# A change to a kernel

A Trainium2 kernel in Tile. Each change is traced through the code before it is run; then its result is given, and at the end why.

## The inputs

From the reference program:

~~~python
kernel_name = 'mk_cond_seq_d4_seqx_r2_1ec00c'
~~~

The reference program's inputs, by name, type and shape:

~~~text
x: float32 [8, 512, 512]
condB_dt: float32 [8]
itok_B_34_63: int32 [8]
fside_Bx16xSxS_0: float32 [8, 16, 512, 512]
itok_B_0_7: int32 [8]
condB_safetyscore: float32 [8]
mask_Bx1xSxS_bk0: bool [8, 1, 512, 512]
L0_cond_A_grid: float32 [2, 512, 512]
L0_cond_B_grid: float32 [3, 512, 512]
L1_cond_W_ada: float32 [512, 1024]
L1_cond_b_ada: float32 [1024]
L1_cond_Wq: float32 [512, 512]
L1_cond_bq: float32 [512]
L1_cond_Wk: float32 [512, 512]
L1_cond_bk: float32 [512]
L1_cond_Wv: float32 [512, 512]
L1_cond_bv: float32 [512]
L1_cond_Wo: float32 [512, 512]
L1_cond_bo: float32 [512]
L1_cond_W1: float32 [512, 2048]
L1_cond_b1: float32 [2048]
L1_cond_W2: float32 [2048, 512]
L1_cond_b2: float32 [512]
L1_cond_g2: float32 [512]
L1_cond_beta2: float32 [512]
L2_cond_Wi: float32 [8, 512, 2048]
L2_cond_bi: float32 [8, 2048]
L2_cond_Wo: float32 [8, 2048, 512]
L2_cond_bo: float32 [8, 512]
L2_cond_gamma: float32 [8, 512]
L2_cond_beta: float32 [8, 512]
L3_cond_U: float32 [512, 32]
L3_cond_V: float32 [512, 32]
L3_cond_safety_bias: float32 [512]
L3_cond_gate_w1: float32 [128, 512]
L3_cond_gate_b1: float32 [128]
L3_cond_gate_w2: float32 [1, 128]
L3_cond_gate_b2: float32 [1]
L3_cond_resp_w: float32 [512, 32]
L3_cond_resp_b: float32 [512]
~~~

## The kernel

This version passes the check below. Parts that the changes do not touch are left out, as marked.

~~~python
import math
from contextlib import ExitStack
import numpy as np
import concourse.bass as bass
import concourse.tile as tile
from concourse import mybir
from concourse.masks import make_identity
from concourse._compat import with_exitstack
F32 = mybir.dt.float32
BF16 = mybir.dt.bfloat16
I32 = mybir.dt.int32
U8 = mybir.dt.uint8
AF = mybir.ActivationFunctionType
ALU = mybir.AluOpType
AX = mybir.AxisListType
PSUM = bass.MemoryType.PSUM
NB = 8
S = 512
D = 512
P = 128
R = 4
NH = 16
HD = 32
FF = 2048
NJ = FF // P
KC = D // P
RK = 32
NEG = -1.0e30
QSCALE = 1.0 / math.sqrt(HD)
LN_EPS = 1e-5
LN_EPS2 = 1e-12
GS_EPS = 1e-8
@with_exitstack
def fused_kernel(ctx: ExitStack, tc: tile.TileContext, a: dict):
    nc = tc.nc
    const = ctx.enter_context(tc.tile_pool(name="const", bufs=1))
    small = ctx.enter_context(tc.tile_pool(name="small", bufs=4))
    xp = ctx.enter_context(tc.tile_pool(name="xp", bufs=1))
    ident = const.tile([P, P], F32, name="ident")
    make_identity(nc, ident)
    mhalf = const.tile([P, R], F32, name="mhalf")
    nc.gpsimd.memset(mhalf, -0.5)
    phalf = const.tile([P, 1], F32, name="phalf")
    nc.gpsimd.memset(phalf, 0.5)
    sc1 = const.tile([P, KC, NB], F32, name="sc1")
    shift = const.tile([P, KC, NB], F32, name="shift")
    eidx = const.tile([1, NB], I32, name="eidx")
    nc.sync.dma_start(eidx, a["eidx"][None, :])
    sigs = const.tile([P, NB], F32, name="sigs")
    nc.sync.dma_start(sigs, a["safety"][None, :].to_broadcast([P, NB]))
    nc.scalar.activation(sigs, sigs, AF.Sigmoid)
    def x_home(b):
        return xp.tile([P, R, D], F32, name=f"x{b}", tag=f"x{b % 4}", bufs=1)
    xt = {b: x_home(b) for b in range(2)}
    def rstd_of(var, eps, n, tag, pin):
        v = small.tile([P, n], F32, name=f"{tag}_v", tag=f"{tag}_v")
        pin(nc.vector.tensor_scalar(v, var, eps, None, ALU.add))
        r = small.tile([P, n], F32, name=f"{tag}_r", tag=f"{tag}_r")
        pin(nc.gpsimd.tensor_tensor(r, v, mhalf[:, :n], ALU.pow))
        return r
    def layernorm(dst, src, eps, tag, pin=lambda i: i):
        n = len(src)
        st = small.tile([P, n, 6], F32, name=f"{tag}_st", tag=f"{tag}_st")
        mv = small.tile([P, n, 2], F32, name=f"{tag}_mv", tag=f"{tag}_mv")
# ... lines 65 to 67 left out
        rs = rstd_of(mv[:, :, 1], eps, n, tag, pin)
# ... lines 69 to 74 left out
    with tc.tile_pool(name="emb", bufs=1) as ep, tc.tile_pool(name="emb_ps", bufs=1, space=PSUM) as eps_:
        wada = ep.tile([P, KC, 2 * D], F32, name="wada")
        nc.sync.dma_start(wada, a["W_ada"].rearrange("(k p) m -> p k m", p=P))
        ti = ep.tile([P, NB], I32, name="ti")
        nc.scalar.dma_start(ti, a["tok"][None, :].to_broadcast([P, NB]))
        freq = ep.tile([P, 2], F32, name="freq")
        nc.scalar.dma_start(freq, a["c_freq"])
        bada = ep.tile([P, 2 * KC], F32, name="bada")
        nc.scalar.dma_start(bada, a["b_ada"])
        tf = ep.tile([P, NB], F32, name="tf")
        nc.vector.tensor_copy(tf, ti)
        nc.vector.tensor_scalar(tf, tf, 40.0, None, ALU.mult)
        ang = ep.tile([P, 2, NB], F32, name="ang")
        for c in range(2):
            nc.vector.tensor_scalar(ang[:, c, :], tf, freq[:, c : c + 1], None, ALU.mult)
        kk = ep.tile([P, 2, NB], F32, name="kk")
# ... lines 91 to 100 left out
        sc = ep.tile([P, KC, NB], F32, name="sc")
        nc.scalar.activation(sc[:, 0:2, :], ang, AF.Sin)
        neg = ep.tile([P, 2, NB], F32, name="neg")
# ... lines 104 to 108 left out
        pe = eps_.tile([P, 2 * KC, NB], F32, name="pe")
# ... lines 110 to 118 left out
    dram = ctx.enter_context(tc.tile_pool(name="x1_dram", bufs=1, space=bass.MemoryType.DRAM))
    grid = grid_stage(tc, a, const, small, dram, xt, layernorm, ident)
    io = ctx.enter_context(tc.tile_pool(name="io", bufs=1))
    g2 = const.tile([P, 2, KC], F32, name="g2")
    nc.scalar.dma_start(g2[:, 0, :], a["g2"])
    nc.scalar.dma_start(g2[:, 1, :], a["beta2"])
    b1 = const.tile([P, NJ], F32, name="b1")
    nc.scalar.dma_start(b1, a["b1"])
    wl3 = const.tile([P, KC, RK], F32, name="wl3")
    x1d = [dram.tile([P, R, D], F32, name=f"x1d_{b}") for b in range(NB)]
# ... lines 129 to 132 left out
def w8(pool, name):
    return pool.tile([P, KC, D], F32, name=name, tag="w8", bufs=4)
def load_w1(nc, t, a, g):
    nc.sync.dma_start(t, a["W1"].rearrange("(k p) f -> p k f", p=P)[:, :, g * D : (g + 1) * D])
def load_w2(nc, t, a, g):
    nc.sync.dma_start(t, a["W2"][g * D : (g + 1) * D, :].rearrange("(j p) d -> p j d", p=P))
def grid_stage(tc, a, const, small, dram, xt, layernorm, ident):
    nc = tc.nc
    with ExitStack() as ctx:
        cp = ctx.enter_context(tc.tile_pool(name="coef", bufs=1))
        nident = cp.tile([P, P], F32, name="nident")
        nc.gpsimd.tensor_scalar_mul(nident, ident, -1.0)
        ce = cp.tile([P, R, D], F32, name="ce")
        cg = cp.tile([P, R, D], F32, name="cg")
        cc = cp.tile([P, R, D], F32, name="cc")
        ca = cp.tile([P, R, D], F32, name="ca")
        cb = cp.tile([P, R, D], F32, name="cb")
        b2 = cp.tile([P, R + 2, D], F32, name="b2")
        gw = cp.tile([P, 16], F32, name="gw")
        nc.scalar.dma_start(gw, a["c_ghost"].to_broadcast([P, 16]))
        dth = const.tile([P, NB], F32, name="dth")
        nc.scalar.dma_start(dth, a["dt"][None, :].to_broadcast([P, NB]))
        nc.vector.tensor_scalar(dth, dth, 0.5, None, ALU.mult)
        xe = cp.tile([2 * NB, D], F32, name="xe")
        def load_halo(t, src):
            nc.sync.dma_start(t[:, 1 : R + 1, :], src.rearrange("(p r) j -> p r j", r=R))
            nc.gpsimd.dma_start(
                t[1:P, 0, :], src[0 : S - R, :].rearrange("(p r) j -> p r j", r=R)[:, R - 1, :]
            )
            nc.gpsimd.dma_start(
                t[0 : P - 1, R + 1, :], src[R:S, :].rearrange("(p r) j -> p r j", r=R)[:, 0, :]
            )
            nc.scalar.dma_start(t[0:1, 0, :], src[0:1, :])
            nc.scalar.dma_start(t[P - 1 : P, R + 1, :], src[S - 1 : S, :])
        def ghost_q(q, rows, tag):
            n = q.shape[0]
            d = small.tile([n, rows, 2], F32, name=f"{tag}_d", tag=f"{tag}_d")
            nc.vector.tensor_tensor(d, q[:, :, 1:513:511], q[:, :, 2:512:509], ALU.subtract)
            nc.vector.scalar_tensor_tensor(
                q[:, :, 0:514:513], d, 3.0, q[:, :, 3:511:507], ALU.mult, ALU.add
            )
        def ghost_ab(ga, gb, rows, tag):
            n = ga.shape[0]
            t = small.tile([n, 2, rows, 8], F32, name=f"{tag}_g", tag=f"{tag}_g")
# ... lines 177 to 189 left out
        with tc.tile_pool(name="raw", bufs=1) as rp:
            a0 = rp.tile([P, R + 2, D], F32, name="a0")
            b0 = rp.tile([P, R + 2, D], F32, name="b0")
            a1 = rp.tile([P, R, D], F32, name="a1")
            b1 = rp.tile([P, R, D], F32, name="b1")
# ... lines 195 to 207 left out
        for n, t in (("e", ce), ("g", cg), ("c", cc), ("a", ca), ("b", cb), ("q", b2)):
            rows = t.shape[1]
            coefs[n] = dram.tile([P, rows, D], F32, name=f"coef_{n}")
            nc.gpsimd.dma_start(coefs[n], t)
        gab = const.tile([P, R, 2, 4], F32, name="gab")
        tab = small.tile([P, R, 4], F32, name="tab", tag="tab", bufs=1)
# ... lines 214 to 219 left out
        gte = const.tile([P, R + 2, 2, 3], F32, name="gte")
# ... lines 221 to 225 left out
        with tc.tile_pool(name="edge", bufs=1) as gp:
            n = 2 * NB
            fe = gp.tile([n, 4, D], F32, name="fe")
            nc.sync.dma_start(fe, a["edge_f"])
            ec = gp.tile([n, 12, D], F32, name="ec")
# ... lines 231 to 235 left out
            sgn = gp.tile([n, 1], F32, name="sgn")
            nc.scalar.dma_start(sgn, a["c_sign"])
            dte = gp.tile([n, 1], F32, name="dte")
# ... lines 239 to 241 left out
            q = gp.tile([n, 3, 514], F32, name="qe")
            nc.vector.tensor_tensor(q[:, :, 1:513], ec[:, 7:10, :], fe[:, 0:3, :], ALU.mult)
            ghost_q(q, 3, "qe")
            t = gp.tile([n, 3, D], F32, name="te")
            nc.vector.tensor_tensor(t, q[:, :, 2:514], q[:, :, 0:512], ALU.subtract)
            pp = gp.tile([n, 3, D], F32, name="pp")
            nc.vector.tensor_tensor(pp, ec[:, 0:3, :], fe[:, 0:3, :], ALU.mult)
            nc.vector.scalar_tensor_tensor(pp, t, -0.5, pp, ALU.mult, ALU.add)
            rr = gp.tile([n, 4, D], F32, name="rr")
            nc.vector.tensor_tensor(rr, ec[:, 3:7, :], fe, ALU.mult)
            acc = gp.tile([n, D], F32, name="acc")
# ... lines 253 to 258 left out
            ga = gp.tile([n, 1, 513], F32, name="gae")
            gb = gp.tile([n, 1, 513], F32, name="gbe")
            s1 = gp.tile([n, D], F32, name="s1")
# ... lines 262 to 272 left out
            xed = dram.tile([2 * NB, D], F32, name="xed")
            nc.gpsimd.dma_start(xed, xe)
        wp = ctx.enter_context(tc.tile_pool(name="l0", bufs=1))
        ps = ctx.enter_context(tc.tile_pool(name="l0_ps", bufs=2, space=PSUM))
        for b in xt:
            f = wp.tile([P, R + 2, D], F32, name=f"f_{b}", tag="f", bufs=2)
            load_halo(f, a["x"][b])
            fc = f[:, 1 : R + 1, :]
            acc = [ps.tile([P, D], F32, name=f"l0_{b}_{r}", tag=f"l0_{r}") for r in range(R)]
            def add(w, rows, first=False, last=False):
                for r in range(R):
                    nc.tensor.matmul(acc[r], lhsT=w, rhs=rows(r), start=first, stop=last)
            q = wp.tile([P, R + 2, 514], F32, name=f"q_{b}", tag="q")
            nc.vector.tensor_tensor(q[:, :, 1:513], b2, f, ALU.mult)
            ghost_q(q, R + 2, "q")
            t = wp.tile([P, R + 2, D], F32, name=f"t_{b}", tag="t")
# ... lines 289 to 293 left out
            ):
                e = wp.tile([P, R, D], F32, name=f"e_{b}_{k}", tag="e", bufs=2)
                nc.vector.tensor_tensor(e, coef, rows, ALU.mult)
                add(ident, lambda r: e[:, r, :])
            ga = wp.tile([P, R, 513], F32, name=f"ga_{b}", tag="ga")
            gb = wp.tile([P, R, 513], F32, name=f"gb_{b}", tag="gb")
# ... lines 300 to 317 left out
):
    nc = tc.nc
    with ExitStack() as ctx:
        wp = ctx.enter_context(tc.tile_pool(name="aw", bufs=1))
        pp = ctx.enter_context(tc.tile_pool(name="ap", bufs=2))
        ps = ctx.enter_context(tc.tile_pool(name="a_ps", bufs=1, space=PSUM))
        pin = tc.keep_in_program_order
        def mm(out, lhsT, rhs, start, stop):
            pin(nc.tensor.matmul(out, lhsT=lhsT, rhs=rhs, start=start, stop=stop))
        def tp(out, src):
            pin(nc.tensor.transpose(out, src, ident))
        w = {}
# ... lines 330 to 332 left out
        bqk = wp.tile([P, 2, KC], F32, name="bqk")
        nc.scalar.dma_start(bqk[:, 0, :], a["bq"])
        nc.scalar.dma_start(bqk[:, 1, :], a["bk"])
        bvc = wp.tile([P, KC], F32, name="bvc")
        nc.scalar.dma_start(bvc, a["bv"].rearrange("(k p) -> p k", p=P))
        bo = wp.tile([P, D], F32, name="bo")
        nc.scalar.dma_start(bo, a["bo"][None, :].to_broadcast([P, D]))
        bvr = io.tile([P, KC, P], F32, name="bvr", tag="v0", bufs=2)
        nc.vector.tensor_copy(bvr, bvc[:, :, None].to_broadcast([P, KC, P]))
        pb = ps.tile([P, D], F32, name="pb", tag="m")
# ... lines 343 to 346 left out
        def load_mask(b, r):
            mu = pp.tile([P, S], U8, name=f"mu_{b}_{r}", tag="mu", bufs=2)
            nc.sync.dma_start(mu, a["mask"][b, 0].rearrange("(p r) k -> r p k", r=R)[r])
            m = pp.tile([P, S], BF16, name=f"mk_{b}_{r}", tag=f"mk{r}", bufs=1)
            pin(nc.scalar.activation(m, mu, AF.Copy, scale=NEG))
            mask[b, r] = m
        def x1_in(b, c):
            tr = ps.tile([P, R, P], F32, name=f"xtr_{b}_{c}", tag="tr", bufs=2)
            for r in range(R):
                tp(tr[:, r, :], xt[b][:, r, c * P : (c + 1) * P])
            t = io.tile([P, S], F32, name=f"x1_{b}_{c}", tag="x1", bufs=4)
            tv = t.rearrange("f (p r) -> f r p", r=R)
            g, h = sc1[:, c, b : b + 1], shift[:, c, b : b + 1]
            if c % 2 == 0:
                pin(nc.scalar.activation(tv, tr, AF.Identity, bias=h, scale=g))
            else:
                pin(nc.vector.tensor_scalar(tv, tr, g, h, ALU.mult, ALU.add))
            x1s[b, c] = t
        def x1_back(b, r):
            tr = ps.tile([P, KC, P], F32, name=f"xb_{b}_{r}", tag="tr", bufs=2)
            for c in range(KC):
                tp(tr[:, c, :], x1s[b, c][:, r::R])
            pin(
                nc.vector.tensor_tensor(
                    xt[b][:, r, :], tr.rearrange("p c f -> p (c f)"), bo, ALU.add
                )
            )
        def block(out, lhsT, rhs):
            def half(h):
                for k in (2 * h, 2 * h + 1):
                    mm(out, lhsT(k), rhs(k), k == 0, k == KC - 1)
            return half
        def q_block(b, c):
            pr = ps.tile([P, S], F32, name=f"pq_{b}_{c}", tag="m")
# ... lines 381 to 385 left out
            t = pp.tile([P, S], F32, name=f"qt_{b}_{c}", tag="qt")
# ... lines 387 to 393 left out
        def k_block(b, c):
            pr = ps.tile([P, S], F32, name=f"pk_{b}_{c}", tag="m")
            half = block(
                pr, lambda k: w["Wk"][:, k, c * P : (c + 1) * P], lambda k: x1s[b, k]
            )
            yield half(0)
            yield half(1)
            t = pp.tile([P, S], F32, name=f"kt_{b}_{c}", tag="kt")
            pin(nc.scalar.activation(t, pr, AF.Identity, bias=bqk[:, 1, c : c + 1]))
            ks[b, c] = t
        def v_block(b, m):
            pr = ps.tile([P, D], F32, name=f"pv_{b}_{m}", tag="m")
            half = block(
                pr,
                lambda k: x1s[b, k][:, m * P : (m + 1) * P],
                lambda k: w["Wv"][:, k, :],
            )
            yield half(0)
            yield half(1)
            t = io.tile([P, D], F32, name=f"v_{b}_{m}", tag=f"v{m}", bufs=2)
            pin(nc.scalar.copy(t, pr))
            vs[b, m] = t
        def o_block(b, r, tag="m"):
            o = ps.tile([P, D], F32, name=f"o_{b}_{r}", tag=tag)
            half = block(
                o, lambda k: cts[b, k][:, r * P : (r + 1) * P], lambda k: w["Wo"][:, k, :]
            )
            yield half(0)
            yield half(1)
            pin(nc.vector.tensor_tensor(xt[b][:, r, :], o, xt[b][:, r, :], ALU.add))
        gs = {}
        L, M = slice(0, D - 1), slice(1, D)
        def gv(out, x, y, op):
            pin(nc.vector.tensor_tensor(out, x, y, op))
            gs["last"] = out[:, 0, 0:1] if len(out.shape) == 3 else out[:, 0:1]
        def coef(n, key, p):
            if key == "e":
                t = xt[n][:, 2 * p : 2 * p + 2, :]
            else:
                tag, bufs = ("gq", 2) if key == "q" else ("gc", 3)
                t = pp.tile([P, 2, D], F32, name=f"g{key}_{n}_{p}", tag=tag, bufs=bufs)
            nc.sync.dma_start(t, grid["coefs"][key][:, 2 * p : 2 * p + 2, :])
            gs[n, key, p] = t
        def grid_loads(n, j):
            if j == -2:
                xt[n] = x_home(n)
                f = pp.tile([P, R + 2, D], F32, name=f"gf_{n}", tag="gf", bufs=1)
                src = a["x"][n]
                nc.sync.dma_start(f[:, 1 : R + 1, :], src.rearrange("(p r) j -> p r j", r=R))
                nc.sync.dma_start(
                    f[1:P, 0, :],
                    src[0 : S - R, :].rearrange("(p r) j -> p r j", r=R)[:, R - 1, :],
                )
                nc.sync.dma_start(
                    f[0 : P - 1, R + 1, :],
                    src[R:S, :].rearrange("(p r) j -> p r j", r=R)[:, 0, :],
                )
                nc.sync.dma_start(f[0:1, 0, :], src[0:1, :])
                nc.sync.dma_start(f[P - 1 : P, R + 1, :], src[S - 1 : S, :])
                gs[n, "f"] = f
            for k, key, p in (
                (-2, "q", 0), (-2, "q", 1), (-1, "e", 0), (-1, "c", 0), (1, "g", 0), (2, "a", 0),
                (4, "b", 0), (4, "q", 2), (6, "e", 1), (7, "c", 1), (8, "g", 1), (9, "a", 1),
                (10, "b", 1),
            ):
                if j == k:
                    coef(n, key, p)
        def grid_gate(i):
            t = gs.pop("last", None)
            if t is not None:
                g = small.tile([P, 1], F32, name=f"gate_{i}", tag="gate", bufs=2)
                pin(nc.gpsimd.tensor_tensor(g, t, t, ALU.add))
        def grid_ghosts(n):
            f = gs[n, "f"]
            m1 = small.tile([P, R, 2, 4], F32, name=f"m1_{n}", tag="gm1", bufs=1)
            m2 = small.tile([P, R + 2, 2, 3], F32, name=f"m2_{n}", tag="gm2", bufs=1)
            def times(out, x, y):
                pin(nc.vector.tensor_tensor(out, x, y, ALU.mult))
# ... lines 472 to 476 left out
            e1 = small.tile([P, R, 2], F32, name=f"e1_{n}", tag="ge1", bufs=2)
            e2 = small.tile([P, R + 2, 2], F32, name=f"e2_{n}", tag="ge2", bufs=1)
# ... lines 479 to 483 left out
        def grid_op(n, op):
# ... lines 485 to 508 left out
            elif key == "x":
# ... lines 510 to 516 left out
                )
                gs["last"] = e[:, 0, 0:1]
                pin(nc.scalar.activation(e, e, AF.Relu))
                x, k = ((xt[n][0:1, 0, :], n), (xt[n][P - 1 : P, R - 1, :], NB + n))[p]
                pin(nc.scalar.dma_start(x, grid["xed"][k : k + 1, :]))
            elif key == "s":
                st = small.tile([P, 2, 6], F32, name=f"gst_{n}_{p}", tag="gst", bufs=2)
                mv = small.tile([P, 2, 2], F32, name=f"gmv_{n}_{p}", tag="gmv", bufs=2)
                rs = small.tile([P, 2], F32, name=f"grs_{n}_{p}", tag="grs", bufs=2)
                for r in range(2):
                    pin(nc.vector.bn_stats(st[:, r, :], e[:, r, :]))
                    pin(nc.vector.bn_aggr(mv[:, r, :], st[:, r, :]))
                pin(nc.vector.tensor_scalar(rs, mv[:, :, 1], LN_EPS, None, ALU.add))
                gs[n, "st"] = mv, rs
            elif key == "n":
                mv, rs = gs[n, "st"]
                sh = small.tile([P, 2], F32, name=f"gsh_{n}_{p}", tag="gsh", bufs=2)
# ... lines 534 to 543 left out
        GRID = {
# ... lines 545 to 548 left out
        def grid_sums(n, j):
            for op in GRID.get(j, "").split():
                if op == "hh":
                    grid_ghosts(n)
                else:
                    grid_op(n, op)
        def grid_pow(n, j):
            if j in (12, 15):
                rs = gs[n, "st"][1]
                pin(nc.gpsimd.tensor_tensor(rs, rs, mhalf[:, 0:2], ALU.pow))
        def grid_step(i, f):
            for n in range(2, NB):
                j = i - (16 * (n - 1) - 8)
                if -2 <= j <= 16:
                    f(n, j)
        head, h0, hT0, wi0 = {}, {}, {}, {}
        def head_load(t):
            if t == 1:
                head["x"] = w8(io, "x_0")
                nc.sync.dma_start(head["x"], x1d[0])
            if t in (3, 5, 11, 16):
                g = (3, 5, 11, 16).index(t)
                wi0[g] = xp.tile([P, KC, D], F32, name=f"w1_{g}", tag=f"x{g}", bufs=1)
                load_w1(nc, wi0[g], a, g)
        def head_stats():
            st = small.tile([P, R, 6], F32, name="h0_st", tag="h0_st", bufs=1)
            mv = small.tile([P, R, 2], F32, name="h0_mv", tag="h0_mv", bufs=1)
            for r in range(R):
                pin(nc.vector.bn_stats(st[:, r, :], head["x"][:, r, :]))
                pin(nc.vector.bn_aggr(mv[:, r, :], st[:, r, :]))
            v = small.tile([P, R], F32, name="h0_v", tag="h0_v", bufs=1)
            pin(nc.vector.tensor_scalar(v, mv[:, :, 1], LN_EPS, None, ALU.add))
            rs = small.tile([P, R], F32, name="h0_r", tag="h0_r", bufs=1)
            pin(nc.gpsimd.tensor_tensor(rs, v, mhalf, ALU.pow))
            head["mv"], head["rs"] = mv, rs
        def head_norm(r):
            mv, rs = head["mv"], head["rs"]
            h0[r] = io.tile([P, D], F32, name=f"h0_{r}", tag=f"v{r}", bufs=2)
            pin(
                nc.vector.tensor_scalar(
                    h0[r], head["x"][:, r, :], mv[:, r, 0:1], rs[:, r : r + 1],
                    ALU.subtract, ALU.mult,
                )
            )
        def head_turn(c):
            hT0[c] = io.tile([P, S], F32, name=f"hT0_{c}", tag="x1", bufs=4)
            tr = ps.tile([P, R, P], F32, name=f"h0tr_{c}", tag="tr", bufs=2)
            for r in range(R):
                tp(tr[:, r, :], h0[r][:, c * P : (c + 1) * P])
            pin(
                nc.vector.tensor_scalar(
                    hT0[c], tr.rearrange("f r p -> f (r p)"), g2[:, 0, c : c + 1],
                    g2[:, 1, c : c + 1], ALU.mult, ALU.add,
                )
            )
        def fill(b, t):
# ... lines 605 to 620 left out
            if n < NB:
                if t == 9:
                    jobs.append(x1_in(n, c) for c in range(KC))
                if t in (11, 12, 13, 14):
                    jobs.append(x1_back(n, t - 11) for _ in range(1))
                if t >= 12:
                    jobs.append(load_mask(n, t - 12) for _ in range(1))
            elif t == 8:
                jobs.append(head_stats() for _ in range(1))
            elif t == 10:
                jobs.append(head_norm(r) for r in range(R))
            elif t >= 12:
                jobs.append(head_turn(t - 12) for _ in range(1))
            for j in jobs:
                yield from j
        bias, ss, sums = {}, {}, {}
        pts, ctxs = {}, {}
        def load_bias(b, c, r):
            for u in range(2):
                hp = 2 * c + u
                bt = pp.tile([P, 2, S], F32, name=f"bt_{b}_{r}_{hp}", tag="bt", bufs=8)
                nc.sync.dma_start(
                    bt,
                    a["bias"][b, 2 * hp : 2 * hp + 2].rearrange("h (p r) k -> r p h k", r=R)[r],
                )
                bias[b, c, r, u] = bt
        def add_mask(b, c, r):
            for u in range(2):
                bt = bias[b, c, r, u]
                pin(
                    nc.gpsimd.tensor_tensor(
                        bt, bt, mask[b, r][:, None, :].to_broadcast([P, 2, S]), ALU.add
                    )
                )
        def scores(b, c, r):
            for i in range(4):
                s = ps.tile([P, S], F32, name=f"s_{b}_{c}_{r}_{i}", tag=f"s{i}")
                o = i * HD
                mm(
                    s, qs[b, c][o : o + HD, r * P : (r + 1) * P], ks[b, c][o : o + HD, :],
                    True, True,
                )
                ss[i] = s
            sums[b, c, r] = pp.tile([P, 4], F32, name=f"sums_{b}_{c}_{r}", tag="sums", bufs=8)
        def softmax(b, c, r, u):
            bt = bias[b, c, r, u]
            for i in range(2):
                h = 2 * u + i
                mn = small.tile([P, 1], F32, name=f"mn_{b}_{c}_{r}_{h}", tag=f"mn{h}")
# ... lines 670 to 680 left out
        def turned(b, c, r, u):
            bt = bias.pop((b, c, r, u))
            for i in range(2):
                h = 2 * u + i
                if r % 2 == 0:
                    pts[b, c, r // 2, h] = pp.tile(
# ... lines 687 to 689 left out
                tr = ps.tile([P, KC, P], F32, name=f"tr_{b}_{c}_{r}_{h}", tag="tr", bufs=2)
# ... lines 691 to 696 left out
        def values(b, c, g):
            if g == 0:
                ctxs[b, c] = ps.tile([P, R, P], F32, name=f"ctx_{b}_{c}", tag="ctx")
# ... lines 700 to 709 left out
        def inverse(b, c, r):
            rs = small.tile([P, 4], F32, name=f"rs_{b}_{c}_{r}", tag="rs")
            pin(nc.vector.reciprocal(rs, sums.pop((b, c, r))))
            rw = pp.tile([P, 4, HD], F32, name=f"rw_{b}_{c}_{r}", tag="rw", bufs=4)
            pin(nc.scalar.copy(rw, rs[:, :, None].to_broadcast([P, 4, HD])))
            sums["w", b, c, r] = rw
        def divide(b, c):
            rb = ps.tile([P, R, P], F32, name=f"rb_{b}_{c}", tag="tr", bufs=2)
            for r in range(R):
                tp(rb[:, r, :], sums.pop(("w", b, c, r)).rearrange("p h d -> p (h d)"))
            rbs = pp.tile([P, S], F32, name=f"rbs_{b}_{c}", tag="rbs", bufs=1)
            pin(nc.scalar.copy(rbs, rb.rearrange("f r p -> f (r p)")))
            ct = pp.tile([P, S], F32, name=f"ct_{b}_{c}", tag="ct", bufs=5)
# ... lines 723 to 727 left out
            cts[b, c] = ct
        def drain(jobs):
            for _ in jobs:
                pass
# ... lines 732 to 784 left out
def mlp_stage(tc, a, small, xp, io, x1d, ident, eidx, sigs, layernorm, phalf, wl3, g2, b1, first):
    nc = tc.nc
    H = 256
    NG = 4
    pin = tc.keep_in_program_order
    with ExitStack() as ctx:
        wp = ctx.enter_context(tc.tile_pool(name="fw", bufs=1))
        ap = ctx.enter_context(tc.tile_pool(name="fa", bufs=2))
        ps = ctx.enter_context(tc.tile_pool(name="f_ps", bufs=2, space=PSUM))
        dp = ctx.enter_context(tc.tile_pool(name="x2_dram", bufs=1, space=bass.MemoryType.DRAM))
        x2d = [dp.tile([P, R, D], F32, name=f"x2d_{b}") for b in range(NB)]
        def mm(out, lhsT, rhs, start, stop):
            pin(nc.tensor.matmul(out, lhsT=lhsT, rhs=rhs, start=start, stop=stop))
        def tp(out, src, idn=ident):
            pin(nc.tensor.transpose(out, src, idn))
        def add(out, x, y, op=ALU.add):
            pin(nc.vector.tensor_tensor(out, x, y, op))
        def gadd(out, x, y, op=ALU.add):
            pin(nc.gpsimd.tensor_tensor(out, x, y, op))
        def quad(t, i, j):
            return t[:, 2 * i : 2 * i + 2, H * j : H * j + H]
        n = 2 * RK
        sb = ap.tile([P, D], F32, name="sb", tag="gamma")
        qm = ap.tile([n, D], F32, name="qm", tag="gamma")
        nc.gpsimd.dma_start(qm[0:RK, :], a["UT"])
        nc.gpsimd.dma_start(qm[RK:n, :], a["VT"])
        below = wp.tile([n, RK], F32, name="below")
        nc.gpsimd.dma_start(below, a["c_below"])
        qbs = {}
        def square(src, other, tag):
            junk = ap.tile([n, D], F32, name=f"junk_{tag}", tag="tmp", bufs=4)
            s = small.tile([n, 1], F32, name=f"{tag}_s", tag=f"{tag}_s")
            pin(nc.vector.tensor_tensor_reduce(junk, src, other, 1.0, 0.0, ALU.mult, ALU.add, s))
            return s
        def inverse_norm(n2):
            d = small.tile([n, 1], F32, name="gs_d", tag="gs_d")
            pin(nc.gpsimd.tensor_tensor(d, n2, phalf[:n], ALU.pow))
            pin(nc.vector.tensor_scalar(d, d, GS_EPS, None, ALU.add))
            r = small.tile([n, 1], F32, name="gs_r", tag="gs_r")
            pin(nc.vector.reciprocal(r, d))
            return r
        def gs_a(i):
            qb = ap.tile([n, D], F32, name=f"qb_{i}", tag="beta", bufs=2)
            for o in (0, RK):
                pin(
                    nc.gpsimd.dma_start(
                        qb[o : o + RK, :], qm[o + i : o + i + 1, None, :].to_broadcast([1, RK, D])
                    )
                )
            qbs[i] = qb
        def gs_b(i):
            qb = qbs.pop(i)
            n2 = square(qb, qb, "gn")
            dot = square(qm, qb, "gd")
            r = inverse_norm(n2)
            al = small.tile([n, 1], F32, name=f"al_{i}", tag="gs_al")
            pin(nc.vector.tensor_scalar(al, dot, r, r, ALU.mult, ALU.mult))
            pin(nc.vector.tensor_tensor(al, al, below[:, i : i + 1], ALU.mult))
            pin(nc.vector.scalar_tensor_tensor(qm, qb, al, qm, ALU.mult, ALU.add))
            if i + 1 < RK:
                gs_a(i + 1)
        def low_rank():
            r = inverse_norm(square(qm, qm, "gn"))
            pin(nc.vector.tensor_scalar(qm, qm, r, None, ALU.mult))
            tr = ps.tile([P, KC, n], F32, name="qtr", tag="tr")
            for c in range(KC):
                tp(tr[:, c, :], qm[:, c * P : (c + 1) * P], ident[:n, :n])
            qd = ap.tile([P, KC, n], F32, name="qd", tag="beta", bufs=2)
            pin(nc.vector.tensor_copy(qd, tr))
            pg = ps.tile([RK, RK], F32, name="pg", tag="tr")
            for c in range(KC):
                mm(pg, qd[:, c, RK:n], qd[:, c, RK:n], c == 0, c == KC - 1)
            g = small.tile([RK, RK], F32, name="gram", tag="gram", bufs=1)
            pin(nc.vector.tensor_copy(g, pg))
            ph = ps.tile([RK, RK], F32, name="ph", tag="tr")
            mm(ph, g, qm[0:RK, 0:RK], True, True)
            h = small.tile([RK, RK], F32, name="hmat", tag="hmat", bufs=1)
            pin(nc.vector.tensor_copy(h, ph))
            pw = ps.tile([P, KC, RK], F32, name="pw", tag="tr")
            for c in range(KC):
                mm(pw[:, c, :], qm[0:RK, c * P : (c + 1) * P], h, True, True)
            pin(nc.vector.tensor_copy(wl3, pw))
        b2 = ap.tile([P, D], F32, name="b2row", tag="bo_e", bufs=1)
        nc.gpsimd.dma_start(b2, a["b2"][None, :].to_broadcast([P, D]))
        gw1 = wp.tile([P, KC, P], F32, name="gw1")
        nc.gpsimd.dma_start(gw1, a["gw1T"].rearrange("(k p) m -> p k m", p=P))
        gb1 = wp.tile([P, 1], F32, name="gb1")
        nc.gpsimd.dma_start(gb1, a["gb1"])
        gw2c = wp.tile([P, 1], F32, name="gw2c")
        nc.gpsimd.dma_start(gw2c, a["gw2T"])
        gw2 = wp.tile([P, P], F32, name="gw2")
        gb2 = wp.tile([P, 1], F32, name="gb2")
        nc.gpsimd.dma_start(gb2, a["gb2"][None, :].to_broadcast([P, 1]))
        rw = wp.tile([P, D], F32, name="rw")
        for r in range(R):
            nc.gpsimd.dma_start(rw[r * RK : (r + 1) * RK, :], a["respT"])
        rb = wp.tile([P, D], F32, name="rb")
        nc.gpsimd.dma_start(rb, a["resp_b"][None, :].to_broadcast([P, D]))
        nc.gpsimd.dma_start(sb, a["safety_bias"][None, :].to_broadcast([P, D]))
        ones = wp.tile([P, P], F32, name="ones")
        def constants():
            pin(nc.vector.tensor_copy(gw2, gw2c.to_broadcast([P, P])))
            add(rb, rb, sb)
            pin(nc.gpsimd.memset(ones, 0.0))
            for r in range(R):
                pin(nc.gpsimd.memset(ones[r * RK : r * RK + 1, :], 1.0))
        NQ = 2 * NB
        wis, wos, xs, bts, tbs, wss, extra = {}, {}, {}, {}, {}, {}, {}
        wis[0], xs[0], bts[0] = first
        def expert(q):
            e = nc.sync.value_load(eidx[0:1, q - NB : q - NB + 1], min_val=0, max_val=7)
            return bass.ds(e, 1)
        def load_wi(q, g):
            t = xp.tile([P, KC, D], F32, name=f"wi_{q}_{g}", tag=f"x{g}", bufs=1)
            if q < NB:
                load_w1(nc, t, a, g)
            else:
                nc.sync.dma_start(
                    t,
                    a["Wi"][expert(q), :, g * D : (g + 1) * D].rearrange(
                        "o (k p) f -> p (o k) f", p=P
                    ),
                )
            wis.setdefault(q, {})[g] = t
        def load_wo(q):
            one = expert(q) if q >= NB else None
            wos[q] = {}
            for g in range(NG):
                t = wp.tile([P, KC, D], F32, name=f"wo_{q}_{g}", tag=f"wo{g}", bufs=1)
# ... lines 914 to 923 left out
        def load_extra(q):
            one = expert(q)
            bi = ap.tile([P, NJ], F32, name=f"bi_{q}", tag="bi")
            nc.sync.dma_start(bi, a["bi"][one].rearrange("o p j -> p (o j)"))
            rows = []
            for n_, bufs in (("bo_e", 1), ("gamma", 2), ("beta", 2)):
                t = ap.tile([P, D], F32, name=f"{n_}_{q}", tag=n_, bufs=bufs)
                nc.sync.dma_start(t, a[n_][one, :].to_broadcast([P, D]))
                rows.append(t)
            cols = ap.tile([P, 2, KC], F32, name=f"cols_{q}", tag="cols")
# ... lines 934 to 938 left out
        def load_x(q):
            xs[q] = w8(io, f"x_{q}")
            nc.sync.dma_start(xs[q], x1d[q] if q < NB else x2d[q - NB])
        def add_row(q):
            row = b2 if q < NB else extra[q][1][0]
            gadd(xs[q], xs[q], row[:, None, :].to_broadcast([P, R, D]))
        hs = {}
        def norm(q):
            h = [ap.tile([P, D], F32, name=f"h_{q}_{r}", tag="tmp", bufs=4) for r in range(R)]
            layernorm(h, [xs[q][:, r, :] for r in range(R)], LN_EPS, "ln1", pin)
            hs[q] = h
        def turn(q, c):
            t = io.tile([P, S], F32, name=f"bt_{q}_{c}", tag="x1", bufs=4)
            tr = ps.tile([P, R, P], F32, name=f"btr_{q}_{c}", tag="tr")
# ... lines 953 to 965 left out
        def b_quads(q):
            def b(i, k, j):
                return bts[q][2 * i + k][:, H * j : H * j + H]
            t1, t2, t4 = (
                ap.tile([P, 2, H], F32, name=f"tb{i}_{q}", tag=f"tb{i}", bufs=1) for i in range(3)
            )
            for k in range(2):
                add(t1[:, k, :], b(0, k, 1), b(0, k, 0), ALU.subtract)
                add(t2[:, k, :], b(1, k, 1), t1[:, k, :], ALU.subtract)
                add(b(0, k, 1), b(1, k, 1), b(0, k, 1), ALU.subtract)
                add(t4[:, k, :], b(1, k, 0), t2[:, k, :], ALU.subtract)
            tbs[q] = {
                "B00": lambda k: b(0, k, 0), "B10": lambda k: b(1, k, 0),
                "B11": lambda k: b(1, k, 1), "T3": lambda k: b(0, k, 1),
                "T1": lambda k: t1[:, k, :], "T2": lambda k: t2[:, k, :],
                "T4": lambda k: t4[:, k, :],
            }
        def w_quads(q, g, f):
            w = wis[q][g]
            A = {(i, j): quad(w, j, i) for i in range(2) for j in range(2)}
            s1, s2, s4 = (
                ap.tile([P, 2, H], F32, name=f"ws{i}_{q}_{g}", tag="ws", bufs=6) for i in (1, 2, 4)
            )
            f(s1, A[1, 0], A[1, 1])
            f(s2, s1, A[0, 0], ALU.subtract)
            f(A[1, 0], A[0, 0], A[1, 0], ALU.subtract)
            f(s4, A[0, 1], s2, ALU.subtract)
            wss[q, g] = {
                "A00": A[0, 0], "A01": A[0, 1], "A11": A[1, 1], "S3": A[1, 0],
                "S1": s1, "S2": s2, "S4": s4,
            }
        L1 = (("A00", "B00"), ("A01", "B10"), ("S2", "T2"), ("S3", "T3"), ("S1", "T1"),
              ("A11", "T4"), ("S4", "B11"))
        def run(q, hooks):
            def go(s):
                for f in hooks.get(s, []):
                    f()
# ... lines 1003 to 1006 left out
            def act_quad(g, i, j):
                return acts[g][:, 2 * j : 2 * j + 2, H * i : H * i + H]
            def s13(g):
                ss[g] = io.tile([P, 2, H], F32, name=f"s_{q}_{g}", tag=f"v{g}", bufs=2)
                add(ss[g], act_quad(g, 1, 0), act_quad(g, 1, 1))
                add(act_quad(g, 1, 0), act_quad(g, 0, 0), act_quad(g, 1, 0), ALU.subtract)
            for g in range(NG):
                acts[g] = ap.tile([P, KC, D], F32, name=f"act_{q}_{g}", tag=f"act{g}", bufs=1)
# ... lines 1015 to 1018 left out
                def gelu(i):
                    for k in (2 * i, 2 * i + 1):
                        j = 4 * g + k
                        pin(
                            nc.scalar.activation(
                                acts[g][:, k, :], acts[g][:, k, :], func, bias=bi[:, j : j + 1]
                            )
                        )
                p = []
                for m, (an, bn) in enumerate(L1):
                    go(7 * g + m)
                    A, B = wss[q, g][an], tbs[q][bn]
                    u = ps.tile([P, 2, H], F32, name=f"u_{q}_{g}_{m}", tag="u", bufs=6)
# ... lines 1032 to 1038 left out
                    if m == 0:
                        u1 = ap.tile([P, 2, H], F32, name=f"u1_{q}_{g}", tag="tmp", bufs=4)
# ... lines 1041 to 1043 left out
                    elif m == 2:
                        u2 = ap.tile([P, 2, H], F32, name=f"u2_{q}_{g}", tag="tmp", bufs=4)
# ... lines 1046 to 1048 left out
                    elif m == 3:
                        u3 = ap.tile([P, 2, H], F32, name=f"u3_{q}_{g}", tag="tmp", bufs=4)
# ... lines 1051 to 1062 left out
            def second(s, A, B, each=None):
                y = ps.tile([P, 2, H], F32, name=f"y_{q}_{s}", tag="u", bufs=6)
# ... lines 1065 to 1077 left out
            def x_add(i, j, t):
                o = quad(x, i, j)
                add(o, t, o)
            def b(i, j):
                return lambda g: quad(wo[g], i, j)
            yu = ap.tile([P, 2, H], F32, name=f"yu_{q}", tag="yu", bufs=1)
            def t2s2(g):
                gadd(tvs[g], quad(wo[g], 1, 1), tvs[g], ALU.subtract)
                add(ss[g], ss[g], act_quad(g, 0, 0), ALU.subtract)
            def t4s4(g):
                gadd(quad(wo[g], 1, 0), quad(wo[g], 1, 0), tvs[g], ALU.subtract)
                add(act_quad(g, 0, 1), act_quad(g, 0, 1), ss[g], ALU.subtract)
# ... lines 1090 to 1108 left out
        def t13(q, g):
            w = wos[q][g]
            t = io.tile([P, 2, H], F32, name=f"t_{q}_{g}", tag=f"v{g}", bufs=2)
            gadd(t, quad(w, 0, 1), quad(w, 0, 0), ALU.subtract)
            gadd(quad(w, 0, 1), quad(w, 1, 1), quad(w, 0, 1), ALU.subtract)
            extra.setdefault(("t", q), {})[g] = t
        outs = {}
        def tail_norm(q, rows):
            if q not in outs:
                outs[q] = dict(
                    ft=ap.tile([P, P], F32, name=f"ft_{q}", tag="ft"), pooled=[],
                )
            v = [xs[q][:, r, :] for r in rows]
            layernorm(v, v, LN_EPS2, "ln2", pin)
        def tail_gamma(q, rows):
            gamma = extra[q][1][1]
            m = xs[q][:, rows[0] : rows[-1] + 1, :]
            pin(
                nc.vector.tensor_tensor(
                    m, m, gamma[:, None, :].to_broadcast([P, len(rows), D]), ALU.mult
                )
            )
        def tail_turn(q, rows, cs):
            cols = extra[q][2]
            t = outs[q]
            if cs[0] == 0:
                t["sum"] = small.tile([P, KC], F32, name=f"pool_{q}_{rows[0]}", tag="pool")
# ... lines 1136 to 1138 left out
            for c in cs:
                tr = ps.tile([P, n_, P], F32, name=f"ytr_{q}_{rows[0]}_{c}", tag="tr")
                for i, r in enumerate(rows):
                    tp(tr[:, i, :], xs[q][:, r, c * P : (c + 1) * P])
                y = ap.tile([P, n_, P], F32, name=f"yT_{q}_{rows[0]}_{c}", tag="tmp", bufs=4)
# ... lines 1144 to 1150 left out
        def tail_feats(q, rows):
            ys = outs[q]["ys"]
            pf = ps.tile([P, P], F32, name=f"pf_{q}_{rows[0]}", tag="tr")
            for c in range(KC):
                for i, r in enumerate(rows):
                    mm(
                        pf[r * RK : (r + 1) * RK, :], wl3[:, c, :], ys[c][:, i, :],
                        c == 0, c == KC - 1,
                    )
            m = slice(rows[0] * RK, (rows[-1] + 1) * RK)
            pin(nc.vector.tensor_copy(outs[q]["ft"][m, :], pf[m, :]))
        def gate(q):
            pooled = outs[q]["pooled"]
            if len(pooled) > 1:
                add(pooled[0], pooled[0], pooled[1])
            pg = ps.tile([P, 1], F32, name=f"pg_{q}", tag="tr")
            for c in range(KC):
                mm(pg, gw1[:, c, :], pooled[0][:, c : c + 1], c == 0, c == KC - 1)
            h1 = small.tile([P, 1], F32, name=f"h1_{q}", tag="h1")
            pin(nc.vector.tensor_scalar(h1, pg, 1.0 / S, gb1, ALU.mult, ALU.add))
            pin(nc.vector.tensor_scalar(h1, h1, 0.0, None, ALU.max))
            outs[q]["h1"] = h1
        def strength(q):
            pz = ps.tile([P, 1], F32, name=f"pz_{q}", tag="tr")
            mm(pz, gw2, outs[q]["h1"], True, True)
            st = small.tile([P, 1], F32, name=f"st_{q}", tag="st")
            pin(nc.scalar.activation(st, pz, AF.Sigmoid, bias=gb2))
            add(st, st, sigs[:, q - NB : q - NB + 1], ALU.mult)
            outs[q]["st"] = st
        def add_beta(q):
            x, st, beta = xs[q], outs[q]["st"], extra[q][1][2]
            pin(nc.vector.scalar_tensor_tensor(beta, rb, st, beta, ALU.mult, ALU.add))
            gadd(x, x, beta[:, None, :].to_broadcast([P, R, D]))
        def tail_out(q, rows):
# ... lines 1185 to 1187 left out
            for r in rows:
                po = ps.tile(
# ... lines 1190 to 1199 left out
                if r % 2:
# ... lines 1201 to 1203 left out
                    )
        def at(hooks, s, f, *args):
            hooks.setdefault(s, []).append(lambda: f(*args))
        w_quads(0, 0, add)
        b_quads(0)
        w_quads(0, 1, gadd)
        gs_a(0)
        for q in range(NQ):
            hooks = {}
            nx = q + 1 if q + 1 < NQ else None
            at(hooks, 0, load_wo, q)
            if nx:
                if nx >= NB:
                    at(hooks, 45, load_extra, nx)
                at(hooks, 2, load_x, nx)
                for g in range(NG):
                    at(hooks, 7 * (g + 1), load_wi, nx, g)
# ... lines 1221 to 1227 left out
            if nx:
                if nx < NB:
                    at(hooks, 33, norm, nx)
                for c in range(KC):
                    at(hooks, 41 + 2 * c, turn, nx, c)
                at(hooks, 50, b_quads, nx)
                at(hooks, 46, w_quads, nx, 0, gadd)
                at(hooks, 50, w_quads, nx, 1, gadd)
            if q < NB:
                for i, s in enumerate((4, 18, 30, 53)):
                    at(hooks, s, gs_b, 4 * q + i)
            if q == 0:
                at(hooks, 10, constants)
            if q == NB:
                at(hooks, 1, low_rank)
            elif q > NB:
                every = range(R)
                o = q - 1
                at(hooks, 8, tail_norm, o, every)
                for c in range(KC):
                    at(hooks, 29 + 2 * c, tail_turn, o, every, [c])
                at(hooks, 37, tail_gamma, o, every)
                at(hooks, 38, tail_feats, o, every)
# ... lines 1251 to 1278 left out
    below = np.zeros((2 * RK, RK), np.float32)
# ... lines 1280 to 1293 left out
    def columns(v):
        return v.reshape(-1, P).T
# ... lines 1296 to 1338 left out
def kernel(**inputs):
# ... lines 1340 to 1343 left out
    aps = {
        n: nc.dram_tensor(f"in_{n}", v.shape, mybir.dt.from_np(v.dtype), kind="ExternalInput").ap()
        for n, v in arrays.items()
    }
    aps["out"] = nc.dram_tensor("out_0", (NB, S, D), F32, kind="ExternalOutput").ap()
# ... lines 1349 to 1353 left out
~~~

## The check

Each version is built for the chip and then run in the instruction-level simulator with its race detector on. The run must end, and the outputs must be finite and agree with the reference within bounds. A version can fail by a data race, a semaphore race, a deadlock, NaN or inf, wrong values, a read of memory that it has not written, or a refusal by the build. The simulator fills memory that was never written with NaN and refuses most reads of bytes that still belong to an earlier tile. Tile gives a tile its slot at its first write; tiles of one tag take their slots in the order in which the code first writes them, while other ready work may be reordered; a deadlock over slots is found when the kernel is built.

## Change 1, to the kernel above

~~~diff
--- before.py
+++ after.py
@@ -355,12 +355,12 @@
             for r in range(R):
                 tp(tr[:, r, :], xt[b][:, r, c * P : (c + 1) * P])
             t = io.tile([P, S], F32, name=f"x1_{b}_{c}", tag="x1", bufs=4)
-            tv = t.rearrange("f (p r) -> f r p", r=R)
+            tv, trv = t.rearrange("f (p r) -> f p r", r=R), tr.rearrange("f r p -> f p r")
             g, h = sc1[:, c, b : b + 1], shift[:, c, b : b + 1]
             if c % 2 == 0:
-                pin(nc.scalar.activation(tv, tr, AF.Identity, bias=h, scale=g))
+                pin(nc.scalar.activation(tv, trv, AF.Identity, bias=h, scale=g))
             else:
-                pin(nc.vector.tensor_scalar(tv, tr, g, h, ALU.mult, ALU.add))
+                pin(nc.vector.tensor_scalar(tv, trv, g, h, ALU.mult, ALU.add))
             x1s[b, c] = t
         def x1_back(b, r):
             tr = ps.tile([P, KC, P], F32, name=f"xb_{b}_{r}", tag="tr", bufs=2)
@@ -434,23 +434,24 @@
                 t = pp.tile([P, 2, D], F32, name=f"g{key}_{n}_{p}", tag=tag, bufs=bufs)
             nc.sync.dma_start(t, grid["coefs"][key][:, 2 * p : 2 * p + 2, :])
             gs[n, key, p] = t
+        def grid_f(n):
+            f = pp.tile([P, R + 2, D], F32, name=f"gf_{n}", tag="gf", bufs=1)
+            src = a["x"][n]
+            def fetch(dst, src):
+                pin(nc.scalar.dma_start(dst, src))
+            fetch(f[:, 1 : R + 1, :], src.rearrange("(p r) j -> p r j", r=R))
+            fetch(
+                f[1:P, 0, :], src[0 : S - R, :].rearrange("(p r) j -> p r j", r=R)[:, R - 1, :]
+            )
+            fetch(f[0 : P - 1, R + 1, :], src[R:S, :].rearrange("(p r) j -> p r j", r=R)[:, 0, :])
+            fetch(f[0:1, 0, :], src[0:1, :])
+            fetch(f[P - 1 : P, R + 1, :], src[S - 1 : S, :])
+            gs[n, "f"] = f
         def grid_loads(n, j):
             if j == -2:
                 xt[n] = x_home(n)
-                f = pp.tile([P, R + 2, D], F32, name=f"gf_{n}", tag="gf", bufs=1)
-                src = a["x"][n]
-                nc.sync.dma_start(f[:, 1 : R + 1, :], src.rearrange("(p r) j -> p r j", r=R))
-                nc.sync.dma_start(
-                    f[1:P, 0, :],
-                    src[0 : S - R, :].rearrange("(p r) j -> p r j", r=R)[:, R - 1, :],
-                )
-                nc.sync.dma_start(
-                    f[0 : P - 1, R + 1, :],
-                    src[R:S, :].rearrange("(p r) j -> p r j", r=R)[:, 0, :],
-                )
-                nc.sync.dma_start(f[0:1, 0, :], src[0:1, :])
-                nc.sync.dma_start(f[P - 1 : P, R + 1, :], src[S - 1 : S, :])
-                gs[n, "f"] = f
+                if n == 2:
+                    grid_f(n)
             for k, key, p in (
                 (-2, "q", 0), (-2, "q", 1), (-1, "e", 0), (-1, "c", 0), (1, "g", 0), (2, "a", 0),
                 (4, "b", 0), (4, "q", 2), (6, "e", 1), (7, "c", 1), (8, "g", 1), (9, "a", 1),
@@ -519,6 +520,8 @@
                 pin(nc.scalar.activation(e, e, AF.Relu))
                 x, k = ((xt[n][0:1, 0, :], n), (xt[n][P - 1 : P, R - 1, :], NB + n))[p]
                 pin(nc.scalar.dma_start(x, grid["xed"][k : k + 1, :]))
+                if p and n + 1 < NB:
+                    grid_f(n + 1)
             elif key == "s":
                 st = small.tile([P, 2, 6], F32, name=f"gst_{n}_{p}", tag="gst", bufs=2)
                 mv = small.tile([P, 2, 2], F32, name=f"gmv_{n}_{p}", tag="gmv", bufs=2)
@@ -583,11 +586,18 @@
             head["mv"], head["rs"] = mv, rs
         def head_norm(r):
             mv, rs = head["mv"], head["rs"]
+            if r == 0:
+                head["sh"] = small.tile([P, R], F32, name="h0_s", tag="h0_s", bufs=1)
+                pin(
+                    nc.vector.scalar_tensor_tensor(
+                        head["sh"], mv[:, :, 0], -1.0, rs, ALU.mult, ALU.mult
+                    )
+                )
             h0[r] = io.tile([P, D], F32, name=f"h0_{r}", tag=f"v{r}", bufs=2)
             pin(
-                nc.vector.tensor_scalar(
-                    h0[r], head["x"][:, r, :], mv[:, r, 0:1], rs[:, r : r + 1],
-                    ALU.subtract, ALU.mult,
+                nc.scalar.activation(
+                    h0[r], head["x"][:, r, :], AF.Identity, bias=head["sh"][:, r : r + 1],
+                    scale=rs[:, r : r + 1],
                 )
             )
         def head_turn(c):
@@ -627,8 +637,8 @@
                     jobs.append(load_mask(n, t - 12) for _ in range(1))
             elif t == 8:
                 jobs.append(head_stats() for _ in range(1))
-            elif t == 10:
-                jobs.append(head_norm(r) for r in range(R))
+            elif t in (10, 11):
+                jobs.append(head_norm(r) for r in (2 * t - 20, 2 * t - 19))
             elif t >= 12:
                 jobs.append(head_turn(t - 12) for _ in range(1))
             for j in jobs:
@@ -806,10 +816,7 @@
         n = 2 * RK
         sb = ap.tile([P, D], F32, name="sb", tag="gamma")
         qm = ap.tile([n, D], F32, name="qm", tag="gamma")
-        nc.gpsimd.dma_start(qm[0:RK, :], a["UT"])
-        nc.gpsimd.dma_start(qm[RK:n, :], a["VT"])
         below = wp.tile([n, RK], F32, name="below")
-        nc.gpsimd.dma_start(below, a["c_below"])
         qbs = {}
         def square(src, other, tag):
             junk = ap.tile([n, D], F32, name=f"junk_{tag}", tag="tmp", bufs=4)
@@ -865,22 +872,27 @@
                 mm(pw[:, c, :], qm[0:RK, c * P : (c + 1) * P], h, True, True)
             pin(nc.vector.tensor_copy(wl3, pw))
         b2 = ap.tile([P, D], F32, name="b2row", tag="bo_e", bufs=1)
-        nc.gpsimd.dma_start(b2, a["b2"][None, :].to_broadcast([P, D]))
         gw1 = wp.tile([P, KC, P], F32, name="gw1")
-        nc.gpsimd.dma_start(gw1, a["gw1T"].rearrange("(k p) m -> p k m", p=P))
         gb1 = wp.tile([P, 1], F32, name="gb1")
-        nc.gpsimd.dma_start(gb1, a["gb1"])
         gw2c = wp.tile([P, 1], F32, name="gw2c")
-        nc.gpsimd.dma_start(gw2c, a["gw2T"])
         gw2 = wp.tile([P, P], F32, name="gw2")
         gb2 = wp.tile([P, 1], F32, name="gb2")
-        nc.gpsimd.dma_start(gb2, a["gb2"][None, :].to_broadcast([P, 1]))
         rw = wp.tile([P, D], F32, name="rw")
-        for r in range(R):
-            nc.gpsimd.dma_start(rw[r * RK : (r + 1) * RK, :], a["respT"])
         rb = wp.tile([P, D], F32, name="rb")
-        nc.gpsimd.dma_start(rb, a["resp_b"][None, :].to_broadcast([P, D]))
-        nc.gpsimd.dma_start(sb, a["safety_bias"][None, :].to_broadcast([P, D]))
+        def load_first():
+            nc.sync.dma_start(b2, a["b2"][None, :].to_broadcast([P, D]))
+            nc.sync.dma_start(qm[0:RK, :], a["UT"])
+            nc.sync.dma_start(qm[RK:n, :], a["VT"])
+            nc.sync.dma_start(below, a["c_below"])
+        def load_constants():
+            nc.sync.dma_start(gw1, a["gw1T"].rearrange("(k p) m -> p k m", p=P))
+            nc.sync.dma_start(gb1, a["gb1"])
+            nc.sync.dma_start(gw2c, a["gw2T"])
+            nc.sync.dma_start(gb2, a["gb2"][None, :].to_broadcast([P, 1]))
+            for r in range(R):
+                nc.sync.dma_start(rw[r * RK : (r + 1) * RK, :], a["respT"])
+            nc.sync.dma_start(rb, a["resp_b"][None, :].to_broadcast([P, D]))
+            nc.sync.dma_start(sb, a["safety_bias"][None, :].to_broadcast([P, D]))
         ones = wp.tile([P, P], F32, name="ones")
         def constants():
             pin(nc.vector.tensor_copy(gw2, gw2c.to_broadcast([P, P])))
@@ -1207,7 +1219,7 @@
         w_quads(0, 0, add)
         b_quads(0)
         w_quads(0, 1, gadd)
-        gs_a(0)
+        load_first()
         for q in range(NQ):
             hooks = {}
             nx = q + 1 if q + 1 < NQ else None
@@ -1234,10 +1246,12 @@
                 at(hooks, 46, w_quads, nx, 0, gadd)
                 at(hooks, 50, w_quads, nx, 1, gadd)
             if q < NB:
-                for i, s in enumerate((4, 18, 30, 53)):
+                for i, s in enumerate((4, 18, 30, 53) if q else (18, 30, 42, 53)):
                     at(hooks, s, gs_b, 4 * q + i)
             if q == 0:
-                at(hooks, 10, constants)
+                at(hooks, 8, gs_a, 0)
+                at(hooks, 10, load_constants)
+                at(hooks, 38, constants)
             if q == NB:
                 at(hooks, 1, low_rank)
             elif q > NB:
~~~

### Trace

1. Hunks in order.
 - `x1_in`: both the PSUM view and the SBUF view go to `f p r` order; PSUM tag `tr`, io tag `x1`.
 - `grid_loads`: five loads of `gf_{n}` (tag `gf`, bufs=1) move into `grid_f`, pinned on the scalar queue. They are called at j == -2 for n=2, else from op "x" with p=1 of batch n-1.
 - `head_norm`: new tile `h0_s` [P, R]; the normalisation moves from DVE to ACT.
 - `fill`: rows 0,1 at t=10 and rows 2,3 at t=11.
 - MLP constants: gpsimd loads become sync loads inside `load_first` and `load_constants`; tags `gamma`, `bo_e`, and pool `fw`.
 - The first `gs_a(0)` moves to step 8 of q=0. `gs_b` at q=0 moves from (4,18,30,53) to (18,30,42,53); `load_constants` is at 10 and `constants` at 38.

2. `x1_in`. Before, t[f, p*4+r] took tr[f, r, p]. Now `tv[f,p,r]` is t[f, p*4+r] and `trv[f,p,r]` is tr[f,r,p], so every element pairs as before. The shape is [128,128,4] on both sides, fp32, with dim 0 the partition. The Trainium skill (PSUM) lets ACT and DVE read PSUM at element alignment; a strided read costs speed only. Closed by the two rearranges.

3. `grid_f`. Could f of n+1 be asked for before f of n is finished? For n, i = 16(n-1)-8+j, so j=-2 of n+1 is j=14 of n; the old request came there. The new one follows `pin(nc.scalar.activation(e, e, AF.Relu))` and the edge-row DMA of p=1. The ACT queue waits for DVE's write of `e`, and the visible later ops, "s" and "n", read `e` and statistics. The GRID table and the middle of `grid_op` are left out, so the exact step of "x" and the first "hh" of n+1 cannot be checked. Names: n=2 is set at j=-2, and n=3..7 by p=1 of n=2..6. No visible line contradicts it.

4. `head_norm`. sh = (mean * -1) * rs, and ACT gives rs*x + sh = (x-mean)*rs. `rs` is written by the pinned gpsimd pow in `head_stats` at t=8, before t=10. `sh` is created at r==0 and used for r=0..3. Per-partition fp32 scale and bias are operands the ACT instruction takes, as the Trainium skill (ScalarE) states. The pairs are (0,1) and (2,3), and `head_turn` begins at t=12, after all four. Each `h0_{r}` has its own tag `v{r}`, so splitting the rows does not reorder a tag. Holds.

5. MLP loads, ownership. `qm` is written in `load_first`, before `gs_a(0)` at step 8 reads it; `below` likewise, before `gs_b(0)` at 18. `b2` is written before the loop, so any `add_row` finds it. `gw2c`, `rb` and `sb` are written at 10 and read by `constants` at 38. `gamma` has two slots, first written in the order qm, sb as before; gamma_8 (q=7, step 45) can take sb's slot, gamma_9 (q=8, step 45) comes after `low_rank` at q=8 step 1. The tiles are F32; the source dtypes of the constants are partly left out, though `below` is np.float32. No fault found here.

6. The moved `gs_b`. Each call runs `square(qb, qb, "gn")` and `square(qm, qb, "gd")`, each writing a `junk` tile of `tag="tmp", bufs=4`, pinned on DVE. Who else holds `tmp`? For q=0, `u1`, `u2`, `u3` in L1 (steps 0..27), and `h = [ap.tile(... tag="tmp", bufs=4) for r in range(R)]` in `norm`. For q=0, nx=1 < NB, so `at(hooks, 33, norm, nx)` runs. It fills all four slots with h_1_0..h_1_3.

7. When are they released? `at(hooks, 41 + 2 * c, turn, nx, c)` gives steps 41, 43, 45, 47. The body of `turn` is partly left out, but its PSUM tile is [P, R, P] and its output holds all S rows of one column chunk c, so each call needs all four h tiles. All four therefore live until the transposes at step 47.

8. Old positions against that window: 4 and 18 lie in L1 (three u tiles plus one junk fit), 30 comes before 33, 53 after 47. The new 42 lies inside 33..47. `gs_b(2)` at q=0 step 42 writes junk_gn as a fifth `tmp` tile with four live. Its slot comes only when an h_1 tile is released, which follows `turn(1, 3)` five steps later.

9. Can step 47 run while that DVE instruction waits? The junk write is pinned, so every later pinned DVE instruction stays behind it: the rest of `gs_b(2)`, the `x_add` updates and any `t2s2`/`t4s4` add on `ss` that comes after step 42. PE reaches step 47's transposes only after the matmuls of 42..46, which are pinned too. Those use `ss` and `act_quad` operands made by DVE adds. `turn`'s `tr` tiles have two slots, so the transposes of 45 and 47 also need earlier evacuations.

10. Is there an escape? `u` has six slots, so PE would not stop on output space alone within five steps. If `turn` evacuated only on ACT and all operands of steps 42..46 had been made before 42, PE could pass. The lines of `second`, the evacuation in `turn` and the schedule of `t2s2`/`t4s4` are left out, so this cannot be excluded. With `turn`'s evacuation on DVE the ring closes: junk waits for h, h for PE's turn, PE for DVE, DVE for junk.

11. Remaining place: `constants` at 38 uses no `tmp` tile. `gs_b(1)` at 30 releases its junk before `norm` without depending on it. `qb` keeps two `beta` slots in the order 0,1,2. Nothing else there blocks.

12. Weighing. The views, the ACT normalisation and the constant loads hold; `grid_f` rests partly on unseen ops. The fault met first is `gs_b(2)` at step 42 of q=0, asking for a `tmp` slot while four h_1 tiles wait for later turns. The forecast is a slot deadlock found at build, with a residual chance that PE can reach step 47 without DVE.

Verdict before the run: it deadlocks (chance of passing: 25 in 100).

### Result

The version deadlocked.

~~~text
DeadlockException: Deadlock detected!
Tile wo_1_0_12088 (needed by I-12089, InstDMACopy from kernel.py::138) is waiting for a slot of tag 'wo0' of pool 'fw' (bufs=1); all of that tag's slots are held by wo_0_0_11512.
Tile wo_1_1_12090 (needed by I-12091, InstDMACopy from kernel.py::138) is waiting for a slot of tag 'wo1' of pool 'fw' (bufs=1); all of that tag's slots are held by wo_0_1_11514.
Tile wo_1_2_12092 (needed by I-12093, InstDMACopy from kernel.py::138) is waiting for a slot of tag 'wo2' of pool 'fw' (bufs=1); all of that tag's slots are held by wo_0_2_11516.
Tile wo_1_3_12094 (needed by I-12095, InstDMACopy from kernel.py::138) is waiting for a slot of tag 'wo3' of pool 'fw' (bufs=1); all of that tag's slots are held by wo_0_3_11518.
Tile wi_2_0_12169 (needed by I-12170, InstDMACopy from kernel.py::136) is waiting for a slot of tag 'x0' of pool 'xp' (bufs=1); all of that tag's slots are held by wi_1_0_11574.
Tile wi_2_1_12232 (needed by I-12233, InstDMACopy from kernel.py::136) is waiting for a slot of tag 'x1' of pool 'xp' (bufs=1); all of that tag's slots are held by wi_1_1_11650.
Tile wi_2_2_12319 (needed by I-12320, InstDMACopy from kernel.py::136) is waiting for a slot of tag 'x2' of pool 'xp' (bufs=1); all of that tag's slots are held by wi_1_2_11737.
Tile x_4_13223 (needed by I-13224, InstDMACopy from kernel.py::953) is waiting for a slot of tag 'w8' of pool 'io' (bufs=4); all of that tag's slots are held by x_0_10328, x_1_11533, x_2_12109, x_3_12666.
Tile wi_2_3_12382 (needed by I-12383, InstDMACopy from kernel.py::136) is waiting for a slot of tag 'x3' of pool 'xp' (bufs=1); all of that tag's slots are held by wi_1_3_11800.
Tile junk_gn_11939 (needed by I-11941, InstCustomDveAnt from kernel.py::824) is waiting for a slot of tag 'tmp' of pool 'fa' (bufs=4); all of that tag's slots are held by h_1_0_11848, h_1_1_11849, h_1_2_11850, h_1_3_11851.
[cut]
~~~

## Trying a fix

Step 8 found this fault: `junk_gn_11939`, needed by I-11941, is `gs_b(2)` at step 42 of q=0, and its four `tmp` slots are held by `h_1_0` to `h_1_3`. The cut message's `wo`, `wi_2` and `x_4` waits are likely consequences. The call must leave the window 33 to 47.

~~~diff
--- before.py
+++ after.py
@@ -1247,5 +1247,5 @@
                 at(hooks, 50, w_quads, nx, 1, gadd)
             if q < NB:
-                for i, s in enumerate((4, 18, 30, 53) if q else (18, 30, 42, 53)):
+                for i, s in enumerate((4, 18, 30, 53) if q else (18, 25, 30, 53)):
                     at(hooks, s, gs_b, 4 * q + i)
             if q == 0:
~~~

Steps 18, 25 and 30 precede `norm` at 33, and 53 follows the last `turn` at 47. Step 25 is m=4 of g=3, the position that 18 has in g=2, so at most three u tiles leave at least one `tmp` slot for a junk. `gs_a(0)` at 8 still comes first, and `qb` keeps two slots. The residual risk lies in left-out lines of the last group and in a race the deadlock hid. Chance of passing: 85 in 100.

The patched version passed the check.

The run confirms that with steps 18, 25, 30 and 53 no slot deadlock remains and the outputs agree; it was not run on a chip. The patch cures the fault. It keeps `gs_a(0)` at 8 and the later first `gs_b`, but gives up the wider spacing: `gs_b(1)` and `gs_b(2)` come earlier. The forecast's count of at least one free `tmp` slot at 25 rests partly on left-out lines. The change's other hunks were not tested alone.

## Why change 1 failed

A new tile of a full tag waits for a release, and here the pinned instructions of one engine cannot pass each other; both come from the code and the message. Before the change, for q from 0 to 6 every `gs_b` lay outside the steps from `norm` at 33 to the last `turn` at 47; for q = 7 `norm` is not hooked, since nx is not below NB. Which pinned work closed the ring is likely vector work, or Pool work pinned behind the `ALU.pow` of that `gs_b`, but that link lies in left-out lines of `turn`, of `second` and of the schedule of `t2s2` and `t4s4`.

On a chip. The build stops while the instructions are being ordered, so no program exists and nothing reaches a chip.

The trace in hindsight. The forecast was right, and step 8 decided it. Steps 9 and 10 left open whether the tensor queue could reach step 47 without the vector engine; the result settles that it could not, though the closing link stays in left-out lines. Step 3 rested on left-out GRID and `grid_op` lines; the patched version, with `grid_f` unchanged, passed, which settles that doubt for the simulator.

To carry over. When a pinned job that takes a scratch tile is moved to another step, list which tiles of that tag are live at the new step; if they fill every slot and their last readers come later, check whether those readers need work pinned behind the job.
